# Completion semaphores of the first phase's DMAs: two-buffer fill of the second layer's slot table, and the bias loads

A Trainium2 kernel in raw Bass, reviewed for correctness before it was run.

## The reference

~~~python
import numpy as np
import jax
import jax.numpy as jnp
def _softmax(x, axis=-1):
    return jax.nn.softmax(x, axis=axis)
def _gelu(x):
    return jax.nn.gelu(x, approximate=True)
def _silu(x):
    return jax.nn.silu(x)
def _sigmoid(x):
    return jax.nn.sigmoid(x)
def _layernorm(x, axis=-1, eps=1e-05):
    m = jnp.mean(x, axis=axis, keepdims=True)
    v = jnp.var(x, axis=axis, keepdims=True)
    return (x - m) / jnp.sqrt(v + eps)
def _scatter_add(tgt, idx, src, axis=0):
    return tgt.at[idx].add(src)
def _segment_sum(src, seg, n):
    return jax.ops.segment_sum(src, seg, n)
kernel_name = 'mk_recurrent_d2_jaxref_r8_8caf19'
def setup_inputs(seed: int=0):
    np.random.seed(seed)
    _w = jnp.asarray
    def _L0_attn_setup():
        import jax, jax.numpy as jnp
        import numpy as np
        D = 128
        H = 16
        S = 256
        B = 2
        LN_EPS = 1e-05
        key = jax.random.key(seed)
        ks = jax.random.split(key, 8)
        x = jax.random.normal(ks[0], (B, S, D), dtype=jnp.float32)
        W_w = jax.random.normal(ks[1], (3 * D, D), dtype=jnp.float32) * 0.02
        W_b = jnp.zeros((3 * D,), dtype=jnp.float32)
        proj_w = jax.random.normal(ks[2], (D, D), dtype=jnp.float32) * 0.02
        proj_b = jnp.zeros((D,), dtype=jnp.float32)
        ln_g = jnp.ones((D,), dtype=jnp.float32)
        ln_b = jnp.zeros((D,), dtype=jnp.float32)
        rpb = jax.random.normal(ks[3], (2 * S - 1, H), dtype=jnp.float32)
        return {'x': x, 'W_w': W_w, 'W_b': W_b, 'proj_w': proj_w, 'proj_b': proj_b, 'ln_g': ln_g, 'ln_b': ln_b, 'rpb': rpb}
    _L0_attn_in = _L0_attn_setup()
    def _L0_ffn_setup():
        import jax, jax.numpy as jnp
        import numpy as np
        B, T, D, DFF, E = (4, 256, 128, 512, 8)
        key = jax.random.key(seed)
        ks = jax.random.split(key, 4)
        s_in = 1.0 / np.sqrt(D)
        s_ff = 1.0 / np.sqrt(DFF)
        return {'x': jax.random.normal(ks[0], (B, T, D), dtype=jnp.float32), 'gate_W': jax.random.normal(ks[1], (D, E), dtype=jnp.float32) * s_in, 'gate_b': jnp.zeros((E,), dtype=jnp.float32), 'W1': jax.random.normal(ks[2], (E, D, DFF), dtype=jnp.float32) * s_in, 'b1': jnp.zeros((E, DFF), dtype=jnp.float32), 'W2': jax.random.normal(ks[3], (E, DFF, D), dtype=jnp.float32) * s_ff, 'b2': jnp.zeros((E, D), dtype=jnp.float32)}
    _L0_ffn_in = _L0_ffn_setup()
    def _L1_attn_setup():
        import jax, jax.numpy as jnp
        import numpy as np
        GAMMA = 0.9
        SCALE_BASE = 512.0
        def _xpos(x, downscale=False):
            B, L, D = x.shape
            half = D // 2
            scale_vec = (jnp.arange(0, D, 2, dtype=jnp.float32) + 0.4 * D) / (1.4 * D)
            power = jnp.arange(L, dtype=jnp.float32) / SCALE_BASE
            scale = scale_vec[None, :] ** power[:, None]
            if downscale:
                scale = 1.0 / scale
            inv_freq = 1.0 / 10000.0 ** (jnp.arange(half, dtype=jnp.float32) / half)
            sinusoid = jnp.arange(L, dtype=jnp.float32)[:, None] * inv_freq[None, :]
            sin = jnp.repeat(jnp.sin(sinusoid) * scale, 2, axis=-1)
            cos = jnp.repeat(jnp.cos(sinusoid) * scale, 2, axis=-1)
            x_even = x[..., 0::2]
            x_odd = x[..., 1::2]
            rot = jnp.stack((-x_odd, x_even), axis=-1).reshape(x.shape)
            return x * cos + rot * sin
        def _get_D(seq_len):
            n = jnp.arange(seq_len, dtype=jnp.float32)[:, None]
            m = jnp.arange(seq_len, dtype=jnp.float32)[None, :]
            D = GAMMA ** jnp.abs(n - m)
            return D
        key = jax.random.key(seed)
        k1, k2, k3, k4 = jax.random.split(key, 4)
        B, L, H, Dh = (8, 256, 128, 128)
        X = jax.random.normal(k1, (B, L, H), dtype=jnp.float32)
        W_Q = jax.random.normal(k2, (H, Dh), dtype=jnp.float32) / H
        W_K = jax.random.normal(k3, (H, Dh), dtype=jnp.float32) / H
        W_V = jax.random.normal(k4, (H, Dh), dtype=jnp.float32) / H
        return {'X': X, 'W_Q': W_Q, 'W_K': W_K, 'W_V': W_V}
    _L1_attn_in = _L1_attn_setup()
    def _L1_ffn_setup():
        import jax, jax.numpy as jnp
        import numpy as np
        B, S, D = (2, 256, 128)
        H = 256
        E = 8
        K = 2
        HS = 256 * 1
        SCALE = 1.0 / float(np.sqrt(D))
        key = jax.random.key(seed)
        ks = jax.random.split(key, 9)
        init = 0.02
        return {'x': jax.random.normal(ks[0], (B, S, D), dtype=jnp.float32), 'Wr': jax.random.normal(ks[1], (D, E), dtype=jnp.float32) * init, 'rb': jnp.zeros((E,), dtype=jnp.float32), 'W1': jax.random.normal(ks[2], (E, D, H), dtype=jnp.float32) * init, 'W2': jax.random.normal(ks[3], (E, H, D), dtype=jnp.float32) * init, 'W3': jax.random.normal(ks[4], (E, D, H), dtype=jnp.float32) * init, 'Ws1': jax.random.normal(ks[5], (D, HS), dtype=jnp.float32) * init, 'Ws2': jax.random.normal(ks[6], (HS, D), dtype=jnp.float32) * init, 'Ws3': jax.random.normal(ks[7], (D, HS), dtype=jnp.float32) * init}
    _L1_ffn_in = _L1_ffn_setup()
    _d = {'L0_attn_x': _L0_attn_in['x'], 'L0_attn_W_w': _L0_attn_in['W_w'], 'L0_attn_W_b': _L0_attn_in['W_b'], 'L0_attn_proj_w': _L0_attn_in['proj_w'], 'L0_attn_proj_b': _L0_attn_in['proj_b'], 'L0_attn_ln_g': _L0_attn_in['ln_g'], 'L0_attn_ln_b': _L0_attn_in['ln_b'], 'L0_attn_rpb': _L0_attn_in['rpb'], 'L0_ffn_gate_W': _L0_ffn_in['gate_W'], 'L0_ffn_gate_b': _L0_ffn_in['gate_b'], 'L0_ffn_W1': _L0_ffn_in['W1'], 'L0_ffn_b1': _L0_ffn_in['b1'], 'L0_ffn_W2': _L0_ffn_in['W2'], 'L0_ffn_b2': _L0_ffn_in['b2'], 'L1_attn_W_Q': _L1_attn_in['W_Q'], 'L1_attn_W_K': _L1_attn_in['W_K'], 'L1_attn_W_V': _L1_attn_in['W_V'], 'L1_ffn_Wr': _L1_ffn_in['Wr'], 'L1_ffn_rb': _L1_ffn_in['rb'], 'L1_ffn_W1': _L1_ffn_in['W1'], 'L1_ffn_W2': _L1_ffn_in['W2'], 'L1_ffn_W3': _L1_ffn_in['W3'], 'L1_ffn_Ws1': _L1_ffn_in['Ws1'], 'L1_ffn_Ws2': _L1_ffn_in['Ws2'], 'L1_ffn_Ws3': _L1_ffn_in['Ws3']}
    _x0 = _d['L0_attn_x']
    _d['L0_attn_x'] = jax.random.normal(jax.random.fold_in(jax.random.key(seed), 1), (16, 256, 128), dtype=_x0.dtype)
    del _x0
    return _d
def reference(L0_attn_x, L0_attn_W_w, L0_attn_W_b, L0_attn_proj_w, L0_attn_proj_b, L0_attn_ln_g, L0_attn_ln_b, L0_attn_rpb, L0_ffn_gate_W, L0_ffn_gate_b, L0_ffn_W1, L0_ffn_b1, L0_ffn_W2, L0_ffn_b2, L1_attn_W_Q, L1_attn_W_K, L1_attn_W_V, L1_ffn_Wr, L1_ffn_rb, L1_ffn_W1, L1_ffn_W2, L1_ffn_W3, L1_ffn_Ws1, L1_ffn_Ws2, L1_ffn_Ws3):
    def _L0_attn_ref(x, W_w, W_b, proj_w, proj_b, ln_g, ln_b, rpb):
        import jax, jax.numpy as jnp
        import numpy as np
        D = 128
        H = 16
        S = 256
        B = 2
        LN_EPS = 1e-05
        b, s, d = x.shape
        hd = d // H
        qkv = x @ W_w.T + W_b
        q, k, v = jnp.split(qkv, 3, axis=-1)
        q, k, v = (z.reshape(b, s, H, hd).transpose(0, 2, 1, 3) for z in (q, k, v))
        attn = jnp.einsum('bhqd,bhkd->bhqk', q, k) / jnp.sqrt(jnp.float32(d))
        causal = jnp.triu(jnp.ones((s, s), dtype=bool), k=1)
        attn = jnp.where(causal[None, None], -jnp.inf, attn)
        rel_idx = jnp.arange(s)[None, :] - jnp.arange(s)[:, None] + (s - 1)
        bias = rpb[rel_idx].transpose(2, 0, 1)
        attn = attn + bias[None]
        w = jax.nn.softmax(attn, axis=-1)
        o = jnp.einsum('bhqk,bhkd->bhqd', w, v)
        o = o.transpose(0, 2, 1, 3).reshape(b, s, d)
        out = o @ proj_w.T + proj_b
        y = x + out
        mu = jnp.mean(y, axis=-1, keepdims=True)
        var = jnp.var(y, axis=-1, keepdims=True)
        return (y - mu) / jnp.sqrt(var + LN_EPS) * ln_g + ln_b
    def _L0_ffn_ref(x, gate_W, gate_b, W1, b1, W2, b2):
        import jax, jax.numpy as jnp
        import numpy as np
        B, T, D, DFF, E = (4, 256, 128, 512, 8)
        b, t, d = x.shape
        num_experts = gate_W.shape[-1]
        logits = jnp.einsum('btd,de->bte', x, gate_W) + gate_b
        top1 = jnp.argmax(logits, axis=-1).reshape(-1)
        flat_x = x.reshape(b * t, d)
        out = jnp.zeros_like(flat_x)
        for e in range(num_experts):
            mask = (top1 == e).astype(x.dtype)[:, None]
            h = jax.nn.gelu(flat_x * mask @ W1[e] + b1[e], approximate=False)
            out = out + (h @ W2[e] + b2[e]) * mask
        return out.reshape(b, t, d)
    def _L1_attn_ref(X, W_Q, W_K, W_V):
        import jax, jax.numpy as jnp
        import numpy as np
        GAMMA = 0.9
        SCALE_BASE = 512.0
        def _xpos(x, downscale=False):
            B, L, D = x.shape
            half = D // 2
            scale_vec = (jnp.arange(0, D, 2, dtype=jnp.float32) + 0.4 * D) / (1.4 * D)
            power = jnp.arange(L, dtype=jnp.float32) / SCALE_BASE
            scale = scale_vec[None, :] ** power[:, None]
            if downscale:
                scale = 1.0 / scale
            inv_freq = 1.0 / 10000.0 ** (jnp.arange(half, dtype=jnp.float32) / half)
            sinusoid = jnp.arange(L, dtype=jnp.float32)[:, None] * inv_freq[None, :]
            sin = jnp.repeat(jnp.sin(sinusoid) * scale, 2, axis=-1)
            cos = jnp.repeat(jnp.cos(sinusoid) * scale, 2, axis=-1)
            x_even = x[..., 0::2]
            x_odd = x[..., 1::2]
            rot = jnp.stack((-x_odd, x_even), axis=-1).reshape(x.shape)
            return x * cos + rot * sin
        def _get_D(seq_len):
            n = jnp.arange(seq_len, dtype=jnp.float32)[:, None]
            m = jnp.arange(seq_len, dtype=jnp.float32)[None, :]
            D = GAMMA ** jnp.abs(n - m)
            return D
        B, L, H = X.shape
        D = _get_D(L)
        Q = _xpos(X @ W_Q)
        K = _xpos(X @ W_K, downscale=True)
        V = X @ W_V
        scores = jnp.einsum('bqd,bkd->bqk', Q, K)
        p_attn = jax.nn.softmax(scores, axis=-1)
        p_attn = p_attn * D[None, :, :]
        return jnp.einsum('bqk,bkv->bqv', p_attn, V)
    def _L1_ffn_ref(x, Wr, rb, W1, W2, W3, Ws1, Ws2, Ws3):
        import jax, jax.numpy as jnp
        import numpy as np
        B, S, D = (2, 256, 128)
        H = 256
        E = 8
        K = 2
        HS = 256 * 1
        SCALE = 1.0 / float(np.sqrt(D))
        logits = jnp.einsum('bsd,de->bse', x, Wr) * SCALE
        _, idx = jax.lax.top_k(logits + rb, K)
        gathered = jnp.take_along_axis(logits, idx, axis=-1)
        w = jax.nn.softmax(gathered, axis=-1)
        w_full = jnp.sum(jax.nn.one_hot(idx, E, dtype=x.dtype) * w[..., None], axis=-2)
        h = jnp.einsum('bsd,edh->bseh', x, W1) * jax.nn.silu(jnp.einsum('bsd,edh->bseh', x, W3))
        expert_out = jnp.einsum('bseh,ehd->bsed', h, W2)
        out = jnp.einsum('bsed,bse->bsd', expert_out, w_full)
        hs = jnp.einsum('bsd,dh->bsh', x, Ws1) * jax.nn.silu(jnp.einsum('bsd,dh->bsh', x, Ws3))
        out = out + jnp.einsum('bsh,hd->bsd', hs, Ws2)
        return out
    x = L0_attn_x
    xn = _layernorm(x, axis=-1)
    s = _L0_attn_ref(xn, L0_attn_W_w, L0_attn_W_b, L0_attn_proj_w, L0_attn_proj_b, L0_attn_ln_g, L0_attn_ln_b, L0_attn_rpb)
    g = _silu(_L0_ffn_ref(xn, L0_ffn_gate_W, L0_ffn_gate_b, L0_ffn_W1, L0_ffn_b1, L0_ffn_W2, L0_ffn_b2))
    x = x + s * g
    xn = _layernorm(x, axis=-1)
    s = _L1_attn_ref(xn, L1_attn_W_Q, L1_attn_W_K, L1_attn_W_V)
    g = _silu(_L1_ffn_ref(xn, L1_ffn_Wr, L1_ffn_rb, L1_ffn_W1, L1_ffn_W2, L1_ffn_W3, L1_ffn_Ws1, L1_ffn_Ws2, L1_ffn_Ws3))
    x = x + s * g
    return x
_drawn_inputs = setup_inputs
def setup_inputs(seed=0):
    import zlib
    import numpy as np
    out = dict(_drawn_inputs(seed))
    spreads = {'L0_attn_W_b': (0.0, 0.8),
     'L0_attn_proj_b': (0.0, 0.343),
     'L0_attn_ln_g': (1.0, 0.2),
     'L0_attn_ln_b': (0.0, 0.1),
     'L0_ffn_gate_b': (0.0, 0.1),
     'L0_ffn_b1': (0.0, 0.1),
     'L0_ffn_b2': (0.0, 0.1),
     'L1_ffn_rb': (0.0, 0.8)}
    factors = {'L0_attn_W_w': 8.0,
     'L0_attn_proj_w': 6.719,
     'L0_attn_rpb': 8.0,
     'L1_attn_W_Q': 8.0,
     'L1_attn_W_K': 8.0,
     'L1_attn_W_V': 8.0,
     'L1_ffn_Wr': 8.0,
     'L1_ffn_W1': 8.0,
     'L1_ffn_W2': 8.0,
     'L1_ffn_W3': 8.0,
     'L1_ffn_Ws1': 8.0,
     'L1_ffn_Ws2': 8.0,
     'L1_ffn_Ws3': 8.0}
    for name, (base, spread) in spreads.items():
        noise = np.random.default_rng([zlib.crc32(name.encode()), seed]).standard_normal(out[name].shape)
        drawn = base * np.exp(spread * noise) if base else spread * noise
        out[name] = jnp.asarray(drawn.astype(out[name].dtype))
    for name, factor in factors.items():
        out[name] = (out[name] * factor).astype(out[name].dtype)
    return out
~~~

## The kernel before

This version failed with a semaphore race:

~~~text
SemaphoreRace: Pool (I-6536) waits for semaphore $101 k_zeroed >= 16, which can be met by Activation (I-3703) (incremented it to 16) and also by Activation (I-3781) (incremented it to 32): on hardware the wait may pass after either.
~~~

Parts that the change does not touch are left out, as marked.

~~~python
from contextlib import ExitStack
import numpy as np
import concourse.bass as bass
from concourse import mybir
F32 = mybir.dt.float32
BF16 = mybir.dt.bfloat16
I32 = mybir.dt.int32
ALU = mybir.AluOpType
ACT = mybir.ActivationFunctionType
X = mybir.AxisListType.X
P = 128
B, S = 16, 256
NT = B * S // P
GT = 4
NG = NT // GT
H, HD = 16, 8
E = 8
F0 = 512
F1 = 256
SLOTS = 256
SHARED = B * S // SLOTS
ROUTED0 = (B * S + E * (SLOTS - 1)) // SLOTS
ROUTED1 = (2 * B * S + E * (SLOTS - 1)) // SLOTS
AHEAD = (6, 8)
ROUTED0 += -ROUTED0 % AHEAD[0]
SHARED0 = 4
XROW = P + 16
WCOLS1 = 6 * P
FIRST = 13
TOPS = 4
OF_DVE1 = tuple(range(6, B))
GATES = (0, 3, 1, 4, 2, 5, 6, 7)
LN_EPS = 1e-5
BIG = 1e30
PARTS = 3
KROWS = PARTS * PARTS * HD
QUAD = 4
EXP_FIRST = QUAD - 1
FILLED = 6
HALF = H // 2
SCALE0 = float(1.0 / np.sqrt(np.float32(P)))
SCALE1 = 1.0 / float(np.sqrt(P))
class Sems:
# ... lines 44 to 47 left out
    def __call__(self, name):
        self.all.append(self.stack.enter_context(self.nc.semaphore(name)))
        return self.all[-1]
    def pair(self, name):
        return [self(f"{name}{u}") for u in range(2)]
    def clear_old(self, sp):
# ... lines 54 to 63 left out
def route1(nc, R, f):
    tag, tops, routed = "r1_", 2, ROUTED1
    with ExitStack() as ctx:
        sem = Sems(nc, ctx)
        ctx.callback(sem.done)
        def sb(name, shape, dt=F32):
            return ctx.enter_context(nc.sbuf_tensor(tag + name, shape, dt))
# ... lines 71 to 82 left out
        prank = ctx.enter_context(nc.psum_tensor(tag + "prank", [P, 512], F32))
        pcount = ctx.enter_context(nc.psum_tensor(tag + "pcount", [P, 512], F32))
        steps, mask_ok, ranked = sem(tag + "steps"), sem(tag + "mask_ok"), sem(tag + "ranked")
        lin, pre, hid = ([sb(f"{name}{u}", [P, 2 * SLOTS]) for u in range(2)] for name in ("lin", "pre", "hid"))
        ph = [[ctx.enter_context(nc.psum_tensor(f"{tag}ph{u}{n}", [P, 512], F32)) for n in range(2)]
              for u in range(2)]
        py = [ctx.enter_context(nc.psum_tensor(f"{tag}py{u}", [P, 512], F32)) for u in range(2)]
# ... lines 90 to 202 left out
def scatter(pool, R, D, tiles):
    for t in tiles:
        pool.indirect_dma_start(D["slots0"], bass.IndirectOffsetOnAxis(ap=R.pos[0][:, t:t + 1], axis=0),
                                R.xn[:, t, 0:P], None).then_inc(R.scattered, 16)
def experts0(nc, R, D):
    tag = "e0_"
    tiles, ahead, C = ROUTED0, AHEAD[0], F0 // P
    with ExitStack() as ctx:
        sem = Sems(nc, ctx)
        ctx.callback(sem.done)
        def sb(name, shape, n=2, dt=F32):
            return [ctx.enter_context(nc.sbuf_tensor(f"{tag}{name}{u}", shape, dt)) for u in range(n)]
# ... lines 215 to 222 left out
        pt = ctx.enter_context(nc.psum_tensor(tag + "pt", [P, 512], F32))
        ph = [[ctx.enter_context(nc.psum_tensor(f"{tag}ph{u}{n}", [P, 2, SLOTS], F32)) for n in range(2)]
              for u in range(2)]
        py = [ctx.enter_context(nc.psum_tensor(f"{tag}py{u}", [P, 512], F32)) for u in range(2)]
# ... lines 227 to 259 left out
        def _(sp):
            sem.clear_old(sp)
            sp.wait_ge(R.scattered, 16 * NT)
            for r in range(ahead):
                load(sp, 0, r)
# ... lines 265 to 361 left out
def combine0(nc, R, D, f):
# ... lines 363 to 365 left out
    with ExitStack() as ctx:
        sem = Sems(nc, ctx)
        ctx.callback(sem.done)
        ring = len(R.arrived)
        def sb(name):
            return [ctx.enter_context(nc.sbuf_tensor(f"{tag}{name}{r}", [P, P], F32)) for r in range(ring)]
        ffn, gate, prod = sb("f"), sb("gate"), sb("prod")
        stats = ctx.enter_context(nc.sbuf_tensor(tag + "stats", [P, NT, 6], F32))
        pt = [ctx.enter_context(nc.psum_tensor(f"{tag}pt{u}", [P, GT * P], F32)) for u in range(2)]
        pg = [ctx.enter_context(nc.psum_tensor(f"{tag}pg{u}", [P, 512], F32)) for u in range(2)]
# ... lines 376 to 489 left out
def first_half(nc, R, D):
    tag = "a0_"
    quads, args, banks = H // QUAD, 3, 3
    last = B * quads
    subtracted = EXP_FIRST
    pieces = ROUTED1 * SLOTS // (P * FILLED)
    with ExitStack() as ctx:
        sem = Sems(nc, ctx)
        ctx.callback(sem.done)
        def sb(name, shape, dt=F32):
            return ctx.enter_context(nc.sbuf_tensor(tag + name, shape, dt))
        def ps(name):
            return ctx.enter_context(nc.psum_tensor(tag + name, [P, 512], F32))
        part = [sb(f"part{u}", [P, PARTS, 2 * S], BF16) for u in range(2)]
        qst = [sb(f"qst{u}", [KROWS, H, S], BF16) for u in range(2)]
        kst = [sb(f"kst{u}", [KROWS, H, S], BF16) for u in range(2)]
        va = [sb(f"va{u}", [P, 2, 2, 2, QUAD, 32]) for u in range(2)]
        low = [sb(f"low{r}", [P, QUAD, P]) for r in range(args)]
        high = [sb(f"high{r}", [P, QUAD, S]) for r in range(args)]
        top = [sb(f"top{r}", [P, 2, QUAD]) for r in range(args)]
        prob = [[sb(f"prob{u}{x}", [P, S + P]) for x in range(QUAD)] for u in range(2)]
        o_raw, o_n, o_t = sb("o_raw", [P, 2, S]), sb("o_n", [P, 2, P]), sb("o_t", [P, S])
        rden = sb("rden", [P, 2 * H])
        stats, mean_var = sb("stats", [P, 2, 6]), sb("mean_var", [P, 2, 2])
        fill = [sb(f"fill{u}", [P, FILLED, XROW]) for u in range(2)]
        bias_q = sb("bias_q", [P, H, S])
        x_stats, x_shift = sb("x_stats", [P, NT, 6]), sb("x_shift", [P, NT])
        bv_wide = sb("bv_wide", [P, P])
        neg_top = [sb(f"neg_top{r}", [P, 2]) for r in range(args)]
        best, first, pos_f = sb("best", [P, NT]), sb("first", [P, NT]), sb("pos_f", [P, NT])
        hit, mask_bf = sb("hit", [P, NT, E]), sb("mask_bf", [P, E, NT], BF16)
        count, upto, slot = sb("count", [P, E, NT]), sb("upto", [P, E, NT]), sb("slot", [P, E, NT])
        over = sb("over", [P, E, B * S // SLOTS])
        tiles, ends, start = sb("tiles", [P, E]), sb("ends", [P, E]), sb("start", [P, E])
        before, owner = sb("before", [P, ROUTED0, E]), sb("owner", [P, ROUTED0])
        var_eps, rstd = sb("var_eps", [P, 2]), sb("rstd", [P, 2])
        yg = sb("yg", [P, 2, P])
        p_qk, p_misc, p_o = ps("p_qk"), ps("p_misc"), ps("p_o")
        p_s = [ps(f"p_s{r}") for r in range(banks)]
        p_t = [ps(f"p_t{r}") for r in range(2)]
        s = {n: sem(tag + n) for n in (
            "w_in", "c_in", "w_x1_in", "flags", "tables", "x_stats_ok", "x_mv", "x_eps_ok", "x_rstd_ok", "x_shift_ok",
            "xn_ok", "x_turned", "xt_ok", "gated", "w_ok", "bv_wide_ok", "bv_projected", "b_proj_ok", "residual_ok",
            "route", "mask_ok", "ranked", "routed", "blanked", "fill_zero", "fill_ok", "neg_ok", "biased",
            "zeros_ok", "ones_ok", "qk_mm", "part1", "part2", "part3", "rest_ok", "v_mm", "v_ok", "scored", "max_ok",
            "low_ok", "exp_ok", "turned", "prob_ok", "weighed", "o_raw_ok", "o_turned", "rden_ok", "on_ok", "on_turned",
            "o_t_ok", "projected", "y_ok", "stats_ok", "mv_ok", "eps_ok", "rstd_ok", "yg_ok", "s_ok")}
        x_in = [sem(f"{tag}x_in{g}") for g in range(NG)]
        bias_in = [sem(f"{tag}bias_in{g}") for g in range(quads)]
        spilled = [[sem(f"{tag}spilled{u}{f}") for f in range(2)] for u in range(2)]
        stacked = [[sem(f"{tag}stacked{u}{f}") for f in range(2)] for u in range(2)]
        block = ctx.enter_context(nc.Block())
        y = p_misc[:, S:2 * S].rearrange("p (t d) -> p t d", t=2)
        def at_parts(b, k, f):
            return ((b % 2 * 2 + k) * 2 + f) * PARTS * P // 2 * S
        def spill(sp, b):
            u = b % 2
            sp.wait_ge(s["part3"], b + 1)
            for f in range(2):
                wait_if(sp, stacked[u][f], 64 * (b // 2))
                for k in range(2):
                    dst = bass.AP(tensor=D["parts"].tensor, offset=at_parts(b, k, f),
                                  ap=[[S, P // 2], [P // 2 * S, PARTS], [1, S]])
                    sp.dma_start(dst, part[u][P // 2 * f:P // 2 * (f + 1), :, k * S:(k + 1) * S]
                                 ).then_inc(spilled[u][f], 16)
        def stack(sp, b, f):
            u = b % 2
            wait_if(sp, s["scored"], H * (b - 2) + HALF * (f + 1))
            sp.wait_ge(spilled[u][f], 32 * (b // 2 + 1))
            heads = slice(HALF * f, HALF * (f + 1))
            src = bass.AP(tensor=D["parts"].tensor, offset=at_parts(b, 1, f),
                          ap=[[0, PARTS], [HALF * S, PARTS * HD], [1, HALF * S]])
            sp.dma_start(kst[u][:, heads, :], src).then_inc(stacked[u][f], 16)
            for i in range(PARTS):
                src = bass.AP(tensor=D["parts"].tensor, offset=at_parts(b, 0, f) + i * P // 2 * S,
                              ap=[[0, PARTS], [HALF * S, HD], [1, HALF * S]])
                sp.dma_start(qst[u][PARTS * HD * i:PARTS * HD * (i + 1), heads, :], src
                             ).then_inc(stacked[u][f], 16)
        x_rows = D["x"].rearrange("(t p) d -> p t d", p=P)
        def load_x(sp, g):
            sp.dma_start(R.x[:, GT * g:GT * (g + 1), :], x_rows[:, GT * g:GT * (g + 1), :]).then_inc(x_in[g], 16)
        def wide(name, n):
            return bass.AP(tensor=D[name].tensor, offset=0, ap=[[0, P], [1, n]])
        @block.sync
        def _(sp):
            load_x(sp, 0)
            load_x(sp, 1)
            sp.dma_start(R.w_qkv[:], D["w_qkv"]).then_inc(s["w_in"], 16)
            sp.dma_start(R.b_qk[:], D["b_qk"]).then_inc(s["w_in"], 16)
            sp.dma_start(R.gate_w[0][:], D["gate_W"]).then_inc(s["w_in"], 16)
            for g in range(2, NG):
                load_x(sp, g)
            sp.dma_start(R.gb[:], wide("gate_b", E)).then_inc(s["c_in"], 16)
            sp.dma_start(R.b_v[:], D["b_v"]).then_inc(s["c_in"], 16)
            sp.dma_start(R.w_proj[:], D["w_proj"]).then_inc(s["c_in"], 16)
            sp.dma_start(R.b_proj[:], wide("b_proj", P)).then_inc(s["c_in"], 16)
            sp.dma_start(R.ln_g[:], wide("ln_g", P)).then_inc(s["c_in"], 16)
            sp.dma_start(R.ln_b[:], wide("ln_b", P)).then_inc(s["c_in"], 16)
            sp.dma_start(R.gate_w[1][:], D["Wr"]).then_inc(s["c_in"], 16)
            sp.dma_start(R.rb[:], wide("rb", E)).then_inc(s["c_in"], 16)
            for b in range(B):
                spill(sp, b)
                stack(sp, b, 0)
                stack(sp, b, 1)
                if b == 1:
                    sp.wait_ge(s["flags"], 7)
                    blank = blank_slots(sp, R, D["slots0"], ROUTED0, s["blanked"])
                    sp.dma_start(R.w_x1[:], D["w_x1"]).then_inc(s["w_x1_in"], 16)
            sp.wait_ge(s["blanked"], blank)
            sp.wait_ge(s["w_x1_in"], 16)
            sp.wait_ge(R.zeroed, 16 * pieces)
        def turn_x(pe, g):
            wait_if(pe, s["xt_ok"], g - 1)
            for k in range(GT):
                t = GT * g + k
                pe.wait_ge(s["xn_ok"], t + 1)
                mm = pe.transpose(p_s[g % 2][:, k * P:(k + 1) * P], R.xn[:, t, 0:P], R.ident[:])
            mm.then_inc(s["x_turned"], 1)
        def gate(pe, g):
            pe.wait_ge(s["xt_ok"], g + 1)
            if g == 0:
                pe.wait_ge(s["w_in"], 16 * 3)
            for t in range(GT * g, GT * (g + 1)):
                mm = pe.matmul(p_misc[:, E * t:E * (t + 1)], R.xt[:, P * t:P * (t + 1)], R.gate_w[0][:],
                               start=True, stop=True)
            mm.then_inc(s["gated"], 1)
        def rank(pe):
            pe.wait_ge(s["mask_ok"], 1)
            flat = mask_bf[:].rearrange("p e t -> p (e t)")
            pe.matmul(p_misc[:, 0:E * NT], R.upper_bf[:], flat, start=True, stop=True)
            pe.matmul(p_misc[:, E * NT:2 * E * NT], R.ones_bf[:], flat, start=True, stop=True).then_inc(s["ranked"], 1)
        def project_bv(pe):
            pe.wait_ge(s["bv_wide_ok"], 1)
            pe.matmul(p_t[0][:, 0:P], bv_wide[:], R.w_proj[:], start=True, stop=True).then_inc(s["bv_projected"], 1)
        def project(pe, b):
            wait_if(pe, s["part3"], b)
            if b == 0:
                pe.wait_ge(s["xt_ok"], 1)
                pe.wait_ge(s["w_ok"], 2)
            if b >= 3:
                pe.wait_ge(s["v_ok"], 2 * (b - 1))
            pe.matmul(p_qk[:, 0:S], R.w_qkv[:, 0:P], R.xt[:, S * b:S * (b + 1)], start=True, stop=True)
            pe.matmul(p_qk[:, S:2 * S], R.w_qkv[:, P:2 * P], R.xt[:, S * b:S * (b + 1)], start=True, stop=True
                      ).then_inc(s["qk_mm"], 1)
        def values_in(b):
            return p_qk if b else p_o
        def values(pe, b):
            if b:
                pe.wait_ge(s["part3"], min(b + 2, B))
            for k in range(2):
                at = S * b + k * P
                mm = pe.matmul(values_in(b)[:, k * P:(k + 1) * P], R.xt[:, at:at + P], R.w_qkv[:, 2 * P:3 * P],
                               start=True, stop=True)
            mm.then_inc(s["v_mm"], 1)
        def score(pe, m, x):
            b, h = m // quads, QUAD * (m % quads) + x
            n = H * b + h
            if h % HALF == 0:
# ... lines 648 to 665 left out
        def weigh(pe, m):
            b, g = divmod(m, quads)
            i2, i1 = divmod(g, 2)
            pe.wait_ge(s["prob_ok"], QUAD * (m + 1))
# ... lines 670 to 709 left out
        def _(pe):
# ... lines 711 to 718 left out
                gate(pe, g - 1)
                if g == 6:
                    project(pe, 1)
            gate(pe, NG - 1)
            project(pe, 2)
            project_bv(pe)
            rank(pe)
            for m in range(2):
                for x in range(QUAD):
                    score(pe, m, x)
            for n in range(last + 8):
                b, g = divmod(n, quads)
                for x in range(QUAD):
                    if n + 2 < last:
                        score(pe, n + 2, x)
                    if n < last:
                        turn(pe, n, x)
                if g == 1 and b + 1 < B:
                    values(pe, b + 1)
                if g == 2 and 3 <= b + 3 < B:
                    project(pe, b + 3)
                if g == 1 and 0 <= b - 1 < B:
                    turn_o(pe, b - 1)
                if g == 2 and 0 <= b - 1 < B:
                    turn_on(pe, b - 1)
                if g == 3 and 0 <= b - 1 < B:
                    project_o(pe, b - 1)
                if 1 <= n <= last:
                    weigh(pe, n - 1)
        def normalise_x(act, g):
            for t in range(GT * g, GT * (g + 1)):
                act.wait_ge(s["x_shift_ok"], g + 1)
                act.activation(R.xn[:, t, 0:P], R.x[:, t, :], ACT.Identity, bias=x_shift[:, t:t + 1],
                               scale=R.rstd[:, t:t + 1]).then_inc(s["xn_ok"], 1)
        def copy_xt(act, g):
            act.wait_ge(s["x_turned"], g + 1)
            act.activation(R.xt[:, GT * P * g:GT * P * (g + 1)], p_s[g % 2][:], ACT.Copy).then_inc(s["xt_ok"], 1)
        def send_fill(act, n):
            act.wait_ge(s["fill_ok"], n + 1)
            rows = P * FILLED
            act.dma_start(D["slots1"][rows * n:rows * (n + 1), :].rearrange("(p n) d -> p (n d)", p=P),
                          fill[n % 2][:].rearrange("p n d -> p (n d)")).then_inc(R.zeroed, 16)
        def first_part(act, b):
            act.wait_ge(s["qk_mm"], b + 1)
            for f in range(2):
                wait_if(act, spilled[b % 2][f], 32 * (b // 2))
            for k in range(2):
                act.activation(part[b % 2][:, 0, k * S:(k + 1) * S], p_qk[:, k * S:(k + 1) * S], ACT.Identity,
                               bias=R.b_qk[:, k:k + 1]).then_inc(s["part1"], 1)
        def second_part(act, b):
            act.wait_ge(s["rest_ok"], 2 * (b + 1))
            act.activation(part[b % 2][:, 1, :], p_qk[:], ACT.Copy).then_inc(s["part2"], 1)
        def read_v(act, b):
            act.wait_ge(s["v_mm"], b + 1)
            wait_if(act, s["weighed"], quads * (b - 1))
            if b < 2:
                act.wait_ge(s["ones_ok"], 4)
            for k in range(2):
                whole = va[b % 2][:, k, :, :, :, :]
                own = bass.AP(tensor=whole.tensor, offset=whole.offset,
                              ap=[whole.ap[0], [2 * QUAD * 32 + 2 * HD, 2], [32, 2 * QUAD], [1, HD]])
                act.activation(own, values_in(b)[:, k * P:(k + 1) * P].rearrange("p (i m d) -> p i m d", i=2, d=HD),
                               ACT.Copy
                               ).then_inc(s["v_ok"], 1)
        def exponent(act, m):
            x, r = EXP_FIRST, m % args
            act.wait_ge(s["neg_ok"], m + 1)
            for t, arg in ((1, high[r]), (0, low[r])):
                act.activation(arg[:, x, :], arg[:, x, :], ACT.Exp, bias=neg_top[r][:, t:t + 1]
                               ).then_inc(s["exp_ok"], 1)
        def numerator(act, m, x):
            n = QUAD * m + x
            act.wait_ge(s["turned"], n + 1)
            wait_if(act, s["weighed"], m - 1)
            if x == EXP_FIRST:
                act.activation(prob[m % 2][x][:], p_t[n % 2][:, 0:S + P], ACT.Copy).then_inc(s["prob_ok"], 1)
            else:
                act.activation(prob[m % 2][x][:], p_t[n % 2][:, 0:S + P], ACT.Exp).then_inc(s["prob_ok"], 1)
        def copy_o(act, b):
            act.wait_ge(s["weighed"], quads * (b + 1))
            wait_if(act, s["o_turned"], b)
            act.activation(o_raw[:].rearrange("p i q -> p (i q)"), p_o[:], ACT.Copy).then_inc(s["o_raw_ok"], 1)
        def copy_ot(act, b):
# ... lines 802 to 805 left out
        def _(act):
# ... lines 807 to 830 left out
            for n in range(last + 8):
                b, g = divmod(n, quads)
                for x in range(QUAD):
                    if n < last:
                        numerator(act, n, x)
                    if n + 1 < last and x == 2:
                        exponent(act, n + 1)
                    if x == 3 and g == 2 and 1 <= b <= pieces:
                        send_fill(act, b - 1)
                    if x == 0 and g == 2 and b + 1 < B:
# ... lines 841 to 860 left out
        def row_max(dve, m, x):
            h, r = QUAD * (m % quads) + x, m % args
            n = QUAD * m + x
            if x == 0:
                wait_if(dve, s["turned"], QUAD * (m - args + 1))
            if x == 0 and m < quads:
                dve.wait_ge(s["biased"], m + 1)
            dve.wait_ge(s["scored"], n + 1)
            for t, cols, at, out in ((1, slice(0, S), slice(0, S), high[r]), (0, slice(S, S + P), slice(P, S), low[r])):
                dve.tensor_tensor_reduce(out=out[:, x, :], in0=p_s[n % banks][:, cols], in1=bias_q[:, h, at],
                                         scale=1.0, scalar=-3.0e38, op0=ALU.add, op1=ALU.max,
                                         accum_out=top[r][:, t, x:x + 1]).then_inc(s["max_ok"], 1)
# ... lines 873 to 995 left out
        def _(dve):
# ... lines 997 to 1020 left out
            for n in range(last + 8):
                b, g = divmod(n, quads)
                for x in range(QUAD):
                    if n + 2 < last:
                        row_max(dve, n + 2, x)
                    route_step(dve, QUAD * n + x)
                    if 0 <= b - 2 < B:
                        if (g, x) == (0, 0):
                            residual(dve, b - 2)
                        if (g, x) == (0, 1):
                            measure(dve, b - 2)
                        if (g, x) == (0, 2):
                            aggregate(dve, b - 2)
                        if (g, x) in ((1, 0), (1, 1)):
                            centre(dve, b - 2, x)
                        if (g, x) in ((1, 2), (1, 3)):
                            affine(dve, b - 2, x - 2)
                    if (g, x) == (2, 0) and 0 <= b - 1 < B:
                        normalise(dve, b - 1)
                    if (g, x) in ((3, 2), (3, 3)) and b + 3 < B:
                        rest(dve, b + 3, (x - 2,))
                    if (g, x) == (0, 3) and 3 <= b + 2 < B:
                        third_part(dve, b + 2)
        def subtract_max(pool, m):
            r = m % args
            pool.wait_ge(s["max_ok"], 2 * (QUAD * m + subtracted))
            for t, arg, w in ((1, high[r], S), (0, low[r], P)):
                pool.tensor_tensor(arg[:, 0:subtracted, :], arg[:, 0:subtracted, :],
                                   top[r][:, t, 0:subtracted].unsqueeze(2).to_broadcast([P, subtracted, w]),
                                   ALU.subtract).then_inc(s["low_ok"], 1)
            pool.wait_ge(s["max_ok"], 2 * QUAD * (m + 1))
            wait_if(pool, s["exp_ok"], 2 * (m - args + 1))
            pool.tensor_tensor(neg_top[r][:], top[r][:, :, EXP_FIRST], R.minus_one[:].to_broadcast([P, 2]), ALU.mult
                               ).then_inc(s["neg_ok"], 1)
        def rstd_x(pool, g):
            of = slice(GT * g, GT * (g + 1))
            pool.wait_ge(s["x_mv"], GT * (g + 1))
            pool.tensor_tensor(R.var_eps[:, of], R.mean_var[:, of, 1], R.eps[:].to_broadcast([P, GT]), ALU.add
                               ).then_inc(s["x_eps_ok"], 1)
            pool.wait_ge(s["x_eps_ok"], g + 1)
            pool.tensor_tensor(R.rstd[:, of], R.var_eps[:, of], R.neg_half[:].to_broadcast([P, GT]), ALU.pow
                               ).then_inc(s["x_rstd_ok"], 1)
        def load_bias(pool, q):
            heads = slice(QUAD * q, QUAD * (q + 1))
            pool.dma_start(bias_q[:, heads, :], D["rpb_rows"][:, heads, :]).then_inc(bias_in[q], 16)
        def mask_bias(pool, q):
            pool.wait_ge(bias_in[q], 16)
            of = bias_q[:, QUAD * q:QUAD * (q + 1), P:S]
            pool.affine_select(out=of, in_=of, compare_op=ALU.is_ge, fill=-BIG, base=0,
                               pattern=[[0, QUAD], [-1, P]], channel_multiplier=1).then_inc(s["biased"], 1)
        def add_b_proj(pool, g):
            if g == 0:
                pool.wait_ge(s["xn_ok"], NT)
                pool.wait_ge(s["b_proj_ok"], 1)
            of = slice(GT * g, GT * (g + 1))
            pool.tensor_tensor(R.s[:, of, :], R.xn[:, of, 0:P], R.b_proj[:].unsqueeze(1).to_broadcast([P, GT, P]),
                               ALU.add).then_inc(s["residual_ok"], 1)
        def fill_ids(pool, n):
            wait_if(pool, R.zeroed, 16 * (n - 1))
            if n < 2:
                pool.wait_ge(s["fill_zero"], 2)
            pool.iota(fill[n % 2][:, :, P:P + 1].bitcast(I32), [[1, FILLED], [0, 1]], base=2 * B * S + P * FILLED * n,
                      channel_multiplier=FILLED).then_inc(s["fill_ok"], 1)
        def inverse_std(pool, b):
            pool.wait_ge(s["mv_ok"], 2 * (b + 1))
            pool.tensor_tensor(var_eps[:], mean_var[:, :, 1], R.eps[:].to_broadcast([P, 2]), ALU.add
                               ).then_inc(s["eps_ok"], 1)
            pool.wait_ge(s["eps_ok"], b + 1)
            wait_if(pool, s["s_ok"], 2 * b)
            pool.tensor_tensor(rstd[:], var_eps[:], R.neg_half[:].to_broadcast([P, 2]), ALU.pow
                               ).then_inc(s["rstd_ok"], 1)
        @block.gpsimd
        def _(pool):
            pool.memset(R.blank[:], 0.0).then_inc(s["flags"], 1)
            pool.memset(R.xn[:, :, P:XROW], 0.0).then_inc(s["flags"], 1)
            pool.memset(R.ident[:], 0.0).then_inc(s["flags"], 1)
            pool.memset(R.ones_bf[:], 1.0).then_inc(s["flags"], 1)
            pool.memset(R.neg_half[:], -0.5).then_inc(s["flags"], 1)
            pool.memset(R.eps[:], LN_EPS).then_inc(s["flags"], 1)
            pool.memset(R.minus_one[:], -1.0).then_inc(s["flags"], 1)
            pool.wait_ge(s["flags"], 7)
            pool.affine_select(out=R.ident[:], in_=R.ident[:], compare_op=ALU.not_equal, fill=1.0, base=0,
                               pattern=[[-1, P]], channel_multiplier=1).then_inc(s["flags"], 1)
            for u in range(2):
                pool.memset(va[u][:], 0.0).then_inc(s["zeros_ok"], 1)
            pool.wait_ge(s["zeros_ok"], 2)
            for u in range(2):
                for k in range(2):
                    whole = va[u][:, k, :, :, :, :]
                    ones = bass.AP(tensor=whole.tensor, offset=whole.offset + HD,
                                   ap=[whole.ap[0], [2 * QUAD * 32 + 2 * HD, 2], [32, 2 * QUAD]])
                    pool.memset(ones, 1.0).then_inc(s["ones_ok"], 1)
            for g in range(NG):
                rstd_x(pool, g)
                if g < quads:
                    load_bias(pool, g)
            pool.affine_select(out=R.upper_bf[:], in_=R.ones_bf[:], compare_op=ALU.is_gt, fill=0.0, base=0,
                               pattern=[[1, P]], channel_multiplier=-1).then_inc(s["tables"], 1)
            pool.iota(R.expert_m8[:], [[1, E]], base=-E, channel_multiplier=0,
                      allow_small_or_imprecise_dtypes=True).then_inc(s["tables"], 1)
# ... lines 1121 to 1127 left out
            for u in range(2):
                pool.memset(fill[u][:], 0.0).then_inc(s["fill_zero"], 1)
            subtract_max(pool, 0)
            mask_bias(pool, 2)
            subtract_max(pool, 1)
            mask_bias(pool, 3)
            for n in range(last + 8):
                b, g = divmod(n, quads)
                if n + 2 < last:
                    subtract_max(pool, n + 2)
                if g == 0 and 0 <= b - 2 < B:
                    inverse_std(pool, b - 2)
                if g == 2 and b % 2 == 0 and b < B:
                    add_b_proj(pool, b // 2)
                if g == 1 and 1 <= b <= pieces:
                    fill_ids(pool, b - 1)
                if n == 6:
# ... lines 1145 to 1148 left out
def second_half(nc, R, D, f):
    tag = "h1_"
    tiles, ahead, C = ROUTED1, AHEAD[1], F1 // P
    with ExitStack() as ctx:
        sem = Sems(nc, ctx)
        ctx.callback(sem.done)
        def sb(name, shape, n=None, dt=F32):
            if n is None:
                return ctx.enter_context(nc.sbuf_tensor(tag + name, shape, dt))
            return [ctx.enter_context(nc.sbuf_tensor(f"{tag}{name}{u}", shape, dt)) for u in range(n)]
# ... lines 1159 to 1171 left out
        bank = [ctx.enter_context(nc.psum_tensor(f"{tag}k{n}", [P, 512], F32)) for n in range(8)]
        pt, ph, py = bank[0], [[bank[1], bank[2]], [bank[3], bank[4]]], [bank[5], bank[6]]
        p_v, p_a, p_b, p_s, p_p, p_o = bank[0], bank[1], bank[2], bank[3:5], bank[5:7], bank[7]
        s = {n: sem(tag + n) for n in (
# ... lines 1176 to 1180 left out
            "first_ok", "mixed", "gate_ok", "pool_prod", "pool_x", "dve_prod", "dve_x", "out_done")}
        first_sent, second_sent = sem.pair(tag + "first_sent"), sem.pair(tag + "second_sent")
        w_in = [sem(f"{tag}w_in{r}") for r in range(ahead)]
        x_ready = [sem(f"{tag}x_ready{r}") for r in range(ahead)]
# ... lines 1185 to 1187 left out
        own = range(SHARED0, SHARED)
        n_own = len(own)
        first, rest = range(0, FIRST), range(FIRST, B)
        def load_w(sp, i):
# ... lines 1192 to 1211 left out
        def _(sp):
# ... lines 1213 to 1224 left out
            for r in range(ahead):
                sp.wait_ge(sent[r], 32 * len(range(r, tiles, ahead)))
            for g in range(NG):
                load_top(sp, g)
# ... lines 1229 to 1589 left out
            dve.reciprocal(best[:], best[:]).then_inc(s["steps"], 1)
            dve.wait_ge(s["steps"], 7)
            for n in range(2):
                dve.tensor_tensor(R.weight[n][:], R.weight[n][:], best[:], ALU.mult).then_inc(s["steps"], 1)
        @block.vector
        def _(dve):
            sh_mult(dve, own[0])
            for i in own:
                if i + 1 in own:
                    sh_mult(dve, i + 1)
                sh_read(dve, i)
                if i == own[1]:
                    weights(dve)
            rotations(dve, first, True, {})
            normalise(dve)
            mult(dve, 0)
            for i in range(tiles):
                if i + 1 < tiles:
                    mult(dve, i + 1)
                read_y(dve, i)
            dve.wait_ge(s["steps"], 9)
            rotations(dve, rest, False, {FIRST: (0, 1), FIRST + 1: (2, 3, 4), FIRST + 2: (5, 6, 7)})
            for n, b in enumerate(OF_DVE1):
                of = slice(2 * b, 2 * b + 2)
                dve.wait_ge(s["s_ok"], 2 * (b + 1))
                dve.wait_ge(s["gate_ok"], GATES.index(b // 2) + 1)
                dve.tensor_tensor(R.s[:, of, :], R.s[:, of, :], f.shared[:, of, :], ALU.mult
                                  ).then_inc(s["dve_prod"], 1)
                dve.wait_ge(s["dve_prod"], n + 1)
                dve.tensor_tensor(R.x[:, of, :], R.x[:, of, :], R.s[:, of, :], ALU.add).then_inc(s["dve_x"], 1)
class Second:
    def __init__(self, nc, ctx):
        def sb(name, shape):
            return ctx.enter_context(nc.sbuf_tensor("f_" + name, shape, F32))
        self.shared = sb("shared", [P, NT, P])
        self.w_sh = sb("w_sh", [P, WCOLS1])
        self.cos_sin, self.decay = sb("cos_sin", [P, 2, 2 * S]), sb("decay", [P, 2, S])
class Resident:
    def __init__(self, nc, ctx):
        def sem(name):
            return ctx.enter_context(nc.semaphore("k_" + name))
        self.scattered, self.zeroed = sem("scattered"), sem("zeroed")
        self.arrived = [sem(f"arrived{r}") for r in range(8)]
        def sb(name, shape, dt=F32):
            return ctx.enter_context(nc.sbuf_tensor("k_" + name, shape, dt))
        self.x, self.xn, self.s = sb("x", [P, NT, P]), sb("xn", [P, NT, XROW]), sb("s", [P, NT, P])
        self.xt = sb("xt", [P, B * S])
        self.gate_w = [sb(f"gate_w{n}", [P, E]) for n in range(2)]
        self.gb, self.rb = sb("gb", [P, E]), sb("rb", [P, E])
        self.w_qkv, self.b_qk, self.b_v = sb("w_qkv", [P, 3 * P]), sb("b_qk", [P, 2]), sb("b_v", [P, 1])
        self.w_proj, self.b_proj = sb("w_proj", [P, P]), sb("b_proj", [P, P])
        self.ln_g, self.ln_b = sb("ln_g", [P, P]), sb("ln_b", [P, P])
        self.w_x1 = sb("w_x1", [P, 5 * P])
        self.ident = sb("ident", [P, P])
        self.ones_bf, self.upper_bf = sb("ones_bf", [P, P], BF16), sb("upper_bf", [P, P], BF16)
        self.neg_half, self.eps, self.zero32 = sb("neg_half", [P, 1]), sb("eps", [P, 1]), sb("zero32", [P, NT])
        self.minus_one = sb("minus_one", [P, 1])
        self.blank = sb("blank", [P, P])
        self.mean_var, self.var_eps, self.rstd = sb("mean_var", [P, NT, 2]), sb("var_eps", [P, NT]), sb("rstd", [P, NT])
        self.expert_m8, self.tile_start = sb("expert_m8", [P, E]), sb("tile_start", [P, B * S // SLOTS])
        self.tile_no = sb("tile_no", [P, ROUTED1])
        self.logits = sb("logits", [P, NT, E])
        self.weight = [sb(f"weight{n}", [P, NT]) for n in range(2)]
        self.pos = [sb(f"pos{n}", [P, NT], I32) for n in range(2)]
        self.pick = [sb(f"pick{n}", [P, NT, E]) for n in range(2)]
        self.tile_expert = sb("tile_expert", [1, ROUTED1], I32)
def build(nc, D):
    D["slots0"] = nc.dram_tensor("slots0", [ROUTED0 * SLOTS, P], F32, kind="Internal").ap()
    D["slots1"] = nc.dram_tensor("slots1", [ROUTED1 * SLOTS, XROW], F32, kind="Internal").ap()
    D["slots_out"] = nc.dram_tensor("slots_out", [ROUTED0 * SLOTS, P], F32, kind="Internal").ap()
    D["tok1"] = nc.dram_tensor("tok1", [(2 * B + ROUTED1) * S, P], F32, kind="Internal").ap()
    D["parts"] = nc.dram_tensor("parts", [2 * PARTS * 2 * P, S], BF16, kind="Internal").ap()
    Sems.before = None
    with ExitStack() as ctx:
        R = Resident(nc, ctx)
        first_half(nc, R, D)
        experts0(nc, R, D)
        f = Second(nc, ctx)
        combine0(nc, R, D, f)
        route1(nc, R, f)
        second_half(nc, R, D, f)
def xpos_tables():
    f = np.float32
# ... lines 1673 to 1682 left out
def kernel(**inputs):
# ... lines 1684 to 1700 left out
    arrays = {
# ... lines 1702 to 1707 left out
        "ln_g": a["L0_attn_ln_g"], "ln_b": a["L0_attn_ln_b"],
        "rpb_rows": np.stack([rpb_t[:, P - 1 - p:P - 1 - p + S] for p in range(P)]),
        "b2": a["L0_ffn_b2"],
        "W_0": np.concatenate([a["L0_ffn_W1"], chunks(a["L0_ffn_W2"]),
# ... lines 1712 to 1719 left out
    D = {k: nc.dram_tensor("in_" + k, v.shape, mybir.dt.from_np(v.dtype), kind="ExternalInput").ap()
         for k, v in arrays.items()}
    D["out"] = nc.dram_tensor("out_0", (B * S, P), F32, kind="ExternalOutput").ap()
# ... lines 1723 to 1727 left out
~~~

## The change

The first phase writes zero rows with running ids into `slots1` from two SBUF buffers, prepared on GpSimd and sent from the scalar queue while attention runs. The change gives each fill buffer its own completion semaphore, so GpSimd waits only for the last DMA that read the buffer it is about to rewrite. The SP engine waits for both totals at the end of the phase. The four bias-load semaphores move to the resident set, and the single `zeroed` counter goes away.

~~~diff
--- before.py
+++ after.py
@@ -533,10 +533,10 @@
             "route", "mask_ok", "ranked", "routed", "blanked", "fill_zero", "fill_ok", "neg_ok", "biased",
             "zeros_ok", "ones_ok", "qk_mm", "part1", "part2", "part3", "rest_ok", "v_mm", "v_ok", "scored", "max_ok",
             "low_ok", "exp_ok", "turned", "prob_ok", "weighed", "o_raw_ok", "o_turned", "rden_ok", "on_ok", "on_turned",
             "o_t_ok", "projected", "y_ok", "stats_ok", "mv_ok", "eps_ok", "rstd_ok", "yg_ok", "s_ok")}
+        fill_sent = sem.pair(tag + "fill_sent")
         x_in = [sem(f"{tag}x_in{g}") for g in range(NG)]
-        bias_in = [sem(f"{tag}bias_in{g}") for g in range(quads)]
         spilled = [[sem(f"{tag}spilled{u}{f}") for f in range(2)] for u in range(2)]
         stacked = [[sem(f"{tag}stacked{u}{f}") for f in range(2)] for u in range(2)]
         block = ctx.enter_context(nc.Block())
         y = p_misc[:, S:2 * S].rearrange("p (t d) -> p t d", t=2)
@@ -596,9 +596,10 @@
                     blank = blank_slots(sp, R, D["slots0"], ROUTED0, s["blanked"])
                     sp.dma_start(R.w_x1[:], D["w_x1"]).then_inc(s["w_x1_in"], 16)
             sp.wait_ge(s["blanked"], blank)
             sp.wait_ge(s["w_x1_in"], 16)
-            sp.wait_ge(R.zeroed, 16 * pieces)
+            for u in range(2):
+                sp.wait_ge(fill_sent[u], 16 * len(range(u, pieces, 2)))
         def turn_x(pe, g):
             wait_if(pe, s["xt_ok"], g - 1)
             for k in range(GT):
                 t = GT * g + k
@@ -756,9 +757,9 @@
         def send_fill(act, n):
             act.wait_ge(s["fill_ok"], n + 1)
             rows = P * FILLED
             act.dma_start(D["slots1"][rows * n:rows * (n + 1), :].rearrange("(p n) d -> p (n d)", p=P),
-                          fill[n % 2][:].rearrange("p n d -> p (n d)")).then_inc(R.zeroed, 16)
+                          fill[n % 2][:].rearrange("p n d -> p (n d)")).then_inc(fill_sent[n % 2], 16)
         def first_part(act, b):
             act.wait_ge(s["qk_mm"], b + 1)
             for f in range(2):
                 wait_if(act, spilled[b % 2][f], 32 * (b // 2))
@@ -1061,11 +1062,11 @@
             pool.tensor_tensor(R.rstd[:, of], R.var_eps[:, of], R.neg_half[:].to_broadcast([P, GT]), ALU.pow
                                ).then_inc(s["x_rstd_ok"], 1)
         def load_bias(pool, q):
             heads = slice(QUAD * q, QUAD * (q + 1))
-            pool.dma_start(bias_q[:, heads, :], D["rpb_rows"][:, heads, :]).then_inc(bias_in[q], 16)
+            pool.dma_start(bias_q[:, heads, :], D["rpb_rows"][:, heads, :]).then_inc(R.bias_in[q], 16)
         def mask_bias(pool, q):
-            pool.wait_ge(bias_in[q], 16)
+            pool.wait_ge(R.bias_in[q], 16)
             of = bias_q[:, QUAD * q:QUAD * (q + 1), P:S]
             pool.affine_select(out=of, in_=of, compare_op=ALU.is_ge, fill=-BIG, base=0,
                                pattern=[[0, QUAD], [-1, P]], channel_multiplier=1).then_inc(s["biased"], 1)
         def add_b_proj(pool, g):
@@ -1075,9 +1076,9 @@
             of = slice(GT * g, GT * (g + 1))
             pool.tensor_tensor(R.s[:, of, :], R.xn[:, of, 0:P], R.b_proj[:].unsqueeze(1).to_broadcast([P, GT, P]),
                                ALU.add).then_inc(s["residual_ok"], 1)
         def fill_ids(pool, n):
-            wait_if(pool, R.zeroed, 16 * (n - 1))
+            wait_if(pool, fill_sent[n % 2], 16 * (n // 2))
             if n < 2:
                 pool.wait_ge(s["fill_zero"], 2)
             pool.iota(fill[n % 2][:, :, P:P + 1].bitcast(I32), [[1, FILLED], [0, 1]], base=2 * B * S + P * FILLED * n,
                       channel_multiplier=FILLED).then_inc(s["fill_ok"], 1)
@@ -1627,9 +1628,10 @@
 class Resident:
     def __init__(self, nc, ctx):
         def sem(name):
             return ctx.enter_context(nc.semaphore("k_" + name))
-        self.scattered, self.zeroed = sem("scattered"), sem("zeroed")
+        self.scattered = sem("scattered")
+        self.bias_in = [sem(f"bias_in{q}") for q in range(H // QUAD)]
         self.arrived = [sem(f"arrived{r}") for r in range(8)]
         def sb(name, shape, dt=F32):
             return ctx.enter_context(nc.sbuf_tensor("k_" + name, shape, dt))
         self.x, self.xn, self.s = sb("x", [P, NT, P]), sb("xn", [P, NT, XROW]), sb("s", [P, NT, P])
~~~

## The check

The check is the build for the chip, then a run in the instruction-level simulator with its race detector on. The run must end, and the outputs must be finite and agree with the reference within bounds. The ways it can end:

A. it passes
B. a data race: two accesses to the same memory (SBUF, PSUM or DRAM) that nothing orders, a PSUM bank conflict among them
C. a semaphore race: a wait that different increments can meet, or an increment or clear that is not ordered with a wait and can change what the wait sees
D. deadlock or hang: instructions wait on each other for ever, whether the build finds the cycle, the simulator stops, or the run times out
E. NaN or inf turns up in an output or on the way
F. wrong values: finite, but they differ from the reference by more than the check allows
G. a read of memory that was never written or still holds another tile's data, or an access out of bounds
H. the build refuses the kernel: no space, an operand or instruction that the hardware rules do not allow, or a check of the builder such as low-precision accumulation
I. the chip stops the program with an error

## The review, before the run

**Fill semaphores, the reported fault.** The old wait counted two concurrent DMAs on one counter, so 16 could come from either. As the Trainium skill's DMA page puts it, each in-flight slot needs its own semaphore, because engines of a later DMA can fill the count.

- Now `send_fill` increments `fill_sent[n % 2]`, and `fill_ids` does `wait_if(pool, fill_sent[n % 2], 16 * (n // 2))`.
- Trips: n=0 and 1 do not wait. n=2 waits for 16 on semaphore 0 (DMA 0), n=3 for 16 on semaphore 1 (DMA 1), n=4 for 32 on semaphore 0 (DMAs 0 and 2).
- DMA n+2 needs `fill_ok >= n + 3`. Its iota comes after GpSimd's wait on DMA n, so each semaphore has at most one DMA in flight and every threshold has one source.

**Counts.** ROUTED1 = (8192 + 2040)//256 = 39, and `pieces` = 39·256/(128·6) = 13 exactly.
- Both `1 <= b <= pieces` conditions give n = 0..12, and the loop reaches b = 17.
- SP waits for 16·7 = 112 and 16·6 = 96, which equal the seven even and six odd DMAs.
- DMA 12 is issued only after GpSimd saw 96, and DMA 11 only after it saw 80, so the final waits are also unambiguous.

**Fill data.** `fill_zero >= 2` precedes the first iota of each buffer. Later iotas touch only column P, after the buffer's send has landed. ACT waits `fill_ok` before reading. The 13 pieces of 768 rows cover all 9984 rows of `slots1`.

**Deadlock.** GpSimd's wait at b = n+1, g = 1 needs the send that ACT issues at b = n-1, g = 2. This is the same dependence as before, two batches old. No new cycle.

**Bias semaphores.** `range(H // QUAD)` gives 4, equal to `quads`. Each is incremented once by `load_bias` and waited at 16 by `mask_bias`. Being resident, they are presumably outside the per-phase clearing, so no clear needs ordering with the GpSimd DMA. Nothing visible reuses them.

**Clearing.** `fill_sent` belongs to the phase's `Sems`, so the next phase's `clear_old` should cover it. SP itself waits for both totals before leaving the block, so all increments are ordered before an SP clear.

**Semaphore budget.** Resident goes from 10 to 13 and the first phase from 78 to 76, so 89 against 88 are live in this phase. Later phases carry the three more in Resident. The message puts `k_zeroed` at $101. If numbers run upwards from about 100, some 150 remain, which leaves room unless two large phases are live together.

**Removed names.** `R.zeroed` no longer exists. Every visible use is replaced: the send, the GpSimd wait and the SP wait. A use in the omitted lines would fail at build. The SP wait before the end of the block already made one unnecessary.

**Other DMA counters in view.**
- `w_in` is waited at its full 48.
- `spilled[u][f]` takes 32 per batch, and SP issues the next spill on that semaphore only after its own `stack` wait.
- `stacked[u][f]` takes 4·16 = 64, matching `64 * (b // 2)`.
- `blanked` is waited at its total.
- Each `x_in[g]` has a single load.

**SBUF, PSUM and numerics.** No tile or instruction operand changes. The phase's PSUM tiles are 1+1+1+3+2 = 8 banks. Arithmetic is untouched; query and key use three bf16 parts, and masked scores near -1e30 go to zero in the exponential.

**Least trust.** The weakest place is what the earlier error may have hidden. If the detector stops at the first fault, later batches and the four phases after this one have not been shown clean. A second shared-counter wait, or an unordered scatter into `slots1` or `tok1`, could sit in the omitted code. The rings in view (`w_in`, `x_ready`, `sent`, `arrived`) already use one semaphore per slot, which speaks against it.

Chances: A 0.69, B 0.07, C 0.09, D 0.03, E 0.01, F 0.05, G 0.02, H 0.03, I 0.01.

Forecast: A.

## The result

The version passed the check. It also gave the right result on a Trainium2 chip.

## Why

The earlier failure names the weak place. The reported wait was for 16 on `k_zeroed`. In the printed code GpSimd waits on it only in `wait_if(pool, R.zeroed, 16 * (n - 1))`, and that asks for 16 at n = 2. The increments to 16 and 32 are the first two sends, n = 0 and n = 1. Neither send waits for the other, so both could be in flight at once.

That ambiguity touches data. The n = 2 iota rewrites the id column of `fill[0]`, which DMA 0 reads. The Trainium skill's DMA page says that engines of a later transfer can fill the count of an earlier one on a shared semaphore. A pass of that wait would then not have shown that `fill[0]` was free.

After the change each buffer has its own counter, `.then_inc(fill_sent[n % 2], 16)`, and GpSimd waits with `wait_if(pool, fill_sent[n % 2], 16 * (n // 2))`. The thresholds are 16 at n = 2 and n = 3, 32 at n = 4 and n = 5, and so on up to 96 at n = 12. DMA n + 2 needs `act.wait_ge(s["fill_ok"], n + 3)` in effect, and GpSimd raises that only after its wait on DMA n. So one DMA at most is in flight on each counter, and each threshold has one source.

The final waits use `16 * len(range(u, pieces, 2))`. With `ROUTED1` = 39, `pieces` is 9984 / 768 = 13. Seven even pieces give 112 and six odd pieces give 96, which are exactly the increments made.

The fill waits form no circle. In code order GpSimd's `fill_ids` for piece n stands at b = n + 1, g = 1. The send it needs, piece n - 2, stands on the scalar queue at b = n - 1, g = 2, well before it. That send itself waits only for `fill_ok` at n - 1, which GpSimd raised at its own b = n - 1, g = 1.

The ids match the rows. The iota gives base + 6p + i, and the send's `"(p n) d -> p (n d)"` puts entry i of partition p at row 6p + i. The largest id is 8192 + 9983 = 18175, the last row of `tok1`.

The bias semaphores keep one increment of 16 each, in `load_bias`, and the wait for 16 in `mask_bias`. Their list has `H // QUAD` = 4 entries, equal to `quads`.

Small slips would have broken this (not run):
- With `16 * (n // 2 + 1)`, GpSimd would wait at n = 0 before its own iota, for a send that waits for that iota: a deadlock.
- With `16 * (n // 2 - 1)`, the n = 2 iota would not wait for DMA 0 at all: a data race on `fill[0]`.
- With 96 for both final waits, SP could leave before the last even piece had landed.

The pass shows that the detector finds no race in the changed version. It does not settle whether moving `bias_in` to the resident set was needed, since no run shown here keeps the new fill counters with the old placement. How the omitted lines clear old semaphores, and how they order any later writes to `slots1` after the fill, cannot be read here; the pass is the support for it.

## On a chip

A simulator pass leaves open how the completions of concurrent DMAs interleave on hardware; the Trainium skill's DMA page measured stale data on trn2 from a shared counter. Here the right result on a Trainium2 chip agrees with the per-buffer argument, which rests on the code, though a right result alone would not exclude a rare bad timing.

## The review in hindsight

The forecast was right. The deciding step was "each semaphore has at most one DMA in flight and every threshold has one source", which came from following `fill_ok` from GpSimd's wait through the iota to the next send on the same buffer. Counting the thirteen pieces as seven and six then closed the final waits.

The doubt placed last, that the first error might hide others, was fair to raise and was answered, for the changed version, by the pass.

Two steps rested on less. The semaphore budget set a count of 89 live semaphores against some 150 inferred from one printed number, "If numbers run upwards from about 100"; that the kernel built shows that they fit. The bias move was accepted with "presumably outside the per-phase clearing". The visible part of that is the creation in `Resident` by `ctx.enter_context` instead of through a phase's `Sems`; the clearing itself is in left-out lines.

## What to carry to other kernels

When DMAs from alternating buffers share one completion counter, ask of each partial wait which transfers may be in flight when it is tested. If more than one can supply the count, give each buffer its own semaphore and wait for 16 times the earlier transfers of that buffer. Then recount the final waits per semaphore, since an odd number of pieces splits unevenly, and check that no transfer on a semaphore beyond those that a wait counts can start before the counted ones have landed.
